# A change to a kernel

A Trainium2 kernel in raw Bass. Each change is traced through the code before it is run; then its result is given, and at the end why.

## The inputs

From the reference program:

~~~python
kernel_name = 'mk_prb_d1_jaxref_r8_7f5ccd'
~~~

The reference program's inputs, by name, type and shape:

~~~text
L0_attn_hidden_states: float32 [2, 1024, 512]
L0_attn_W_in: float32 [2048, 512]
L0_attn_conv_w: float32 [1024, 4]
L0_attn_conv_b: float32 [1024]
L0_attn_Wx: float32 [64, 1024]
L0_attn_dt_ln_w: float32 [32]
L0_attn_b_ln_w: float32 [16]
L0_attn_c_ln_w: float32 [16]
L0_attn_Wdt: float32 [1024, 32]
L0_attn_dt_bias: float32 [1024]
L0_attn_A: float32 [1024, 16]
L0_attn_D_param: float32 [1024]
L0_attn_W_out: float32 [512, 1024]
L0_ffn_W_gate: float16 [1792, 512]
L0_ffn_W_up: float16 [1792, 512]
L0_ffn_W_down: float16 [512, 1792]
~~~

## The kernel

This version passes the check below.

~~~python
from contextlib import ExitStack
import concourse.bass as bass
from concourse import mybir
F32 = mybir.dt.float32
F32R = mybir.dt.float32r
F16 = mybir.dt.float16
ALU = mybir.AluOpType
ACT = mybir.ActivationFunctionType
AX = mybir.AxisListType
P = 128
BATCH, SEQ, H = 2, 1024, 512
D, N, TAPS, R = 1024, 16, 4, 32
M = 1792
T = 512
HALVES = SEQ // T
CHUNKS = BATCH * HALVES
TT = T // P
HT = H // P
DT = D // P
MT = M // P
G = 2
Q = DT // G
ST = T // G
SB = ST // P
LN_EPS, RMS_EPS = 1e-5, 1e-6
SSM = R + 2 * N
UP = T + TAPS - 1
DTR = 3 * R
JOBS = (
    {0: [("GT", 0, 0, 3)], 1: [("YT", i, i, i) for i in range(4)], 2: [("WO", 0, 0, 3)], 3: [("WO", 1, 0, 3)],
     4: [("WO", 2, 0, 3)], 5: [("WO", 3, 0, 3)], 6: [("GT", 1, 0, 3)], 7: [("Z", i, i, i) for i in range(4)],
     **{8 + i: [("GT", 2 + i, 0, 3)] for i in range(6)},
     **{14 + j: [(kind, 2 * j + i, 2 * m + i, 2 * m + i) for m, kind in enumerate(("UD", "XT")) for i in range(2)]
        for j in range(2)}},
    {**{j: [("UT", j, 0, 3)] for j in range(DT)}, 8: [("SSM", 0, 0, 7)],
     10: [*(("YT", i, i, i) for i in range(4)), ("UD", 0, 3, 3)], 11: [("DTT", 0, 0, 0), ("WO", 0, 1, 3)],
     12: [("Z", i, i, i) for i in range(4)],
     **{13 + i: [("WO", 1 + i, 0, 2), ("UD", 1 + i, 3, 3)] for i in range(3)}},
)
ORDER = tuple([(kind, i) for n in range(N) for kind, i, _, _ in jobs.get(n, [])] for jobs in JOBS)
STEP_OF = tuple({(kind, i): n for n in range(N) for kind, i, _, _ in jobs.get(n, [])} for jobs in JOBS)
QUARTER_OF = tuple({(kind, i): n * Q + q for n in range(N) for kind, i, q, _ in jobs.get(n, [])} for jobs in JOBS)
SOFT_STEP = (8, 13)
RMS_STEP = 10
NORM_STEP = 9
def build(nc, x, w_in, conv_w, conv_b, w_x, dt_ln, b_ln, c_ln, w_dt, dt_bias, a_mat, d_par, w_out, w_gu, w_dn,
          b_rows, wdn_rows, out):
    with ExitStack() as ctx:
        def sb(name, shape, dt=F32):
            return ctx.enter_context(nc.sbuf_tensor(name, shape, dt))
        def bank(name):
            return ctx.enter_context(nc.psum_tensor(name, [P, 512], F32))
        def sem(name):
            return ctx.enter_context(nc.semaphore(name))
        wx = sb("wx", [P, DT, SSM])
        wdt = sb("wdt", [DTR, D], F32R)
        cw = sb("cw", [P, DT, TAPS])
        cb = sb("cb", [P, DT])
        dtb = sb("dtb", [P, DT])
        dpar = sb("dpar", [P, DT])
        amat = sb("amat", [P, DT, N])
        lnw = sb("lnw", [P, SSM])
        ident = sb("ident", [P, P])
        minus_half = sb("minus_half", [P, TT * 3])
        win = sb("win", [P, 2, HT, P])
        wgu = sb("wgu", [P, 2, 2, HT, P], F16)
        wdn = sb("wdn", [P, 2, H], F32R)
        wout = sb("wout", [P, Q, H])
        brow = sb("brow", [P, 2, T])
        xin = sb("xin", [P, TT, H])
        acc = sb("acc", [P, TT, H])
        yT = sb("yT", [P, G, TT, Q * P])
        cn = sb("cn", [P, TT, N])
        xnT = sb("xnT", [P, HT, T])
        xhi = sb("xhi", [P, HT, T], F16)
        xlo = sb("xlo", [P, HT, T], F16)
        u = sb("u", [P, DT, T])
        gate = sb("gate", [P, DT, T])
        delta = sb("delta", [P, G, Q, T])
        du = sb("du", [P, G, Q, T])
        h = sb("h", [P, 2, Q, T])
        b = sb("b", [P, 2, Q, T])
        shared = sb("shared", [P, 3 * T + 2 * UP])
        conv = shared[:, 0:3 * T].rearrange("p (s t) -> p s t", t=T)
        upad = shared[:, 3 * T:3 * T + 2 * UP].rearrange("p (s t) -> p s t", t=UP)
        sig = sb("sig", [P, 2, T])
        ud = sb("ud", [P, 2, T])
        state = sb("state", [P, 2, DT, N])
        carry = sb("carry", [P, 2, DT, TAPS - 1])
        stats = sb("stats", [P, TT, 6])
        meanvar = sb("meanvar", [P, TT, 2])
        veps = sb("veps", [P, TT])
        rstd = sb("rstd", [P, TT])
        nmr = sb("nmr", [P, TT])
        ssn = sb("ssn", [P, TT, SSM])
        ms = sb("ms", [P, TT, 3])
        mse = sb("mse", [P, TT, 3])
        rms = sb("rms", [P, TT, 3])
        dtT = sb("dtT", [DTR, T], F32R)
        th = sb("th", [P, ST])
        v = sb("v", [P, ST])
        hf = sb("hf", [P, 2, ST])
        hhi = sb("hhi", [P, 2, ST], F32R)
        hlo = sb("hlo", [P, 2, ST], F32R)
        xn = shared[:, 0:TT * H].rearrange("p (t h) -> p t h", h=H)
        ss, sq, sw = (shared[:, i * TT * SSM:(i + 1) * TT * SSM].rearrange("p (t k) -> p t k", k=SSM) for i in range(3))
        dts = shared[:, 3 * TT * SSM:3 * TT * SSM + TT * (DTR + N)].rearrange("p (t k) -> p t k", k=DTR + N)
        bT = shared[0:DTR + N, UP * 3:UP * 3 + T]
        wdt_raw, wdt_rounded = (gate[0:DTR, 2 * i:2 * i + 2].rearrange("p s t -> p (s t)") for i in range(2))
        wdn16 = yT[:].rearrange("p g t d -> p (g t d)").bitcast(F16)[:, 0:MT * H]
        HALF = MT // 2 * H
        wdn_stage = [z[:].rearrange("p g q t -> p (g q t)")[:, 0:HALF] for z in (delta, du)]
        pA = [bank(f"pA{i}") for i in range(2)]
        pT = [bank(f"pT{i}") for i in range(2)]
        pG = bank("pG")
        pO = [bank(f"pO{i}") for i in range(SB)]
        pX = bank("pX")
        s_const, s_wdn16, s_x = sem("consts_in"), sem("wdn16_in"), sem("x_in")
        s_win, s_gu, s_wd, s_brow = ([sem(f"{n}{i}") for i in range(2)] for n in ("win_in", "gu_in", "wdn_in", "brow_in"))
        s_wo, s_brows, s_out, s_stored = sem("wout_in"), sem("b_rows_stored"), sem("out_stored"), sem("wdn_stored")
        s_zeroed, s_ident, s_half, s_wdn, s_passed = (sem(n) for n in (
            "zeroed", "ident_done", "half_done", "wdn_rounded", "passed"))
        s_full, s_read = sem("side_bank_full"), sem("side_bank_read")
        s_stats, s_mv, s_veps, s_rstd, s_nmr, s_xn, s_xhi, s_xlo, s_acc = (sem(n) for n in (
            "stats", "meanvar", "veps", "rstd", "minus_mean_rstd", "xn", "x_high", "x_low", "acc_is_x"))
        s_head, s_upad, s_conv, s_tail, s_tanh_side, s_sig, s_silu = (sem(n) for n in (
            "upad_head", "upad_tile", "tap_added", "carry_kept", "side_tanh", "sigmoid", "silu"))
        s_ss, s_ms, s_mse, s_rms, s_sw, s_ssn, s_cn = (sem(n) for n in (
            "ss", "mean_squares", "ms_eps", "rms", "ss_weighted", "ss_normed", "c_kept"))
        s_dts, s_wdt = sem("dt_parts"), sem("w_dt_parts")
        s_relu, s_soft, s_ud = (sem(n) for n in ("z_relu", "soft", "u_d"))
        s_delta, s_du = ([sem(f"{n}_half{i}") for i in range(2)] for n in ("delta", "du"))
        s_b, s_keep, s_exp, s_scan, s_hT, s_stt = (sem(n) for n in (
            "b_done", "state_kept", "exp_done", "scan_done", "h_turned", "y_added"))
        s_up, s_tanh, s_v, s_hf, s_hhi, s_hlo, s_down, s_ffn = (sem(n) for n in (
            "up_done", "tanh_done", "v_done", "hf_done", "hhi_done", "hlo_done", "down_done", "ffn_added"))
        RING, ONE, BROW0 = 2, 1, 4
        N_SIDE = (len(ORDER[0]), len(ORDER[1]))
        def job(c, g, kind, i):
            return (c + 1) * sum(N_SIDE) + (N_SIDE[0] if g else 0) + ORDER[g].index((kind, i))
        def filled(k):
            return k + 1
        def emptied(k):
            return k + 1 + ONE
        def alone(c):
            return isinstance(c, int) and (c < 0 or c == CHUNKS)
        def bank_of(c, k):
            return (pX, pT[0])[k % 2] if alone(c) else pX
        def of_phase(ph, n, q=0, count=1):
            return ph * (N * count) + n * count + q + 1
        def unit(ph, n):
            return ph * MT + n + 1
        def silu(c, g, j):
            return (c + g) * (2 * DT) + (0 if g else DT) + j
        def phases(eng, phase):
            phase(-1, 0, False, False, False, True)
            phase(-1, 1, False, False, True, False)
            phase(0, 0, True, False, True, True)
            with eng.Fori(0, CHUNKS - 2) as c:
                phase(c, 1, True, True, True, False)
                phase(c + 1, 0, True, True, True, True)
            phase(CHUNKS - 2, 1, True, True, True, False)
            phase(CHUNKS - 1, 0, True, True, True, False)
            phase(CHUNKS - 1, 1, True, True, False, False)
            phase(CHUNKS, 0, False, True, False, False)
        def at_quarter(g, n, q):
            return [(kind, i, (m - n) * Q + q0, (m - n) * Q + q1) for m in range(n + 1)
                    for kind, i, q0, q1 in JOBS[g].get(m, []) if m * Q + q0 <= n * Q + q <= m * Q + q1]
        def missing(g, n, q, post, work, ahead):
            return [(kind, i) for m in range(N) for kind, i, _, last in JOBS[g].get(m, [])
                    if m * Q + last + 1 == n * Q + q and not does(kind, post, work, ahead)]
        def does(kind, post, work, ahead):
            return post if kind in ("YT", "WO") else ahead if kind == "XT" else work
        def ended(g, n, q, post, work, ahead):
            return [(kind, i) for m in range(N) for kind, i, _, last in JOBS[g].get(m, [])
                    if m * Q + last + 1 == n * Q + q and does(kind, post, work, ahead)]
        def scan_before(c, g):
            return not (isinstance(c, int) and c * G + g < 1)
        def make_delta(eng, p, pg, half):
            qs = slice(half * (Q // 2), (half + 1) * (Q // 2))
            eng.wait_ge(s_soft, p * 3 + 3)
            eng.tensor_tensor(delta[:, pg, qs], delta[:, pg, qs], du[:, pg, qs], ALU.add).then_inc(s_delta[half], 1)
        def make_du(eng, p, pg, half):
            lo = half * (Q // 2)
            eng.wait_ge(s_delta[half], p + 1)
            eng.tensor_tensor(du[:, pg, lo:lo + Q // 2], delta[:, pg, lo:lo + Q // 2],
                              u[:, pg * Q + lo:pg * Q + lo + Q // 2], ALU.mult).then_inc(s_du[half], 1)
        def plain(eng):
            eng.sem_inc(s_passed, 1)
        consts = [(wx[:], w_x), (cw[:], conv_w), (cb[:], conv_b), (dtb[:], dt_bias),
                  (dpar[:], d_par), (amat[:], a_mat), (lnw[:, 0:R], dt_ln.partition_broadcast(P)),
                  (lnw[:, R:R + N], b_ln.partition_broadcast(P)), (lnw[:, R + N:SSM], c_ln.partition_broadcast(P))]
        consts += [(wdt_raw[i * R:(i + 1) * R], w_dt) for i in range(3)]
        block = ctx.enter_context(nc.Block())
        @block.sync
        def _(sp):
            sp.dma_start(xin[:], x[0]).then_inc(s_x, 16)
            sp.dma_start(win[:, 0], w_in[0, 0]).then_inc(s_win[0], 16)
            for tile, dram in consts:
                sp.dma_start(tile, dram).then_inc(s_const, 16)
            sp.dma_start(wdn16, w_dn).then_inc(s_wdn16, 16)
            sp.sem_inc(s_out, 16)
            def load_win(c, g, j):
                k = silu(c, g, j)
                part = 0 if g else 1
                if not (isinstance(k, int) and k < 2):
                    before = (c, g, j - 2) if j >= 2 else (c, 0, j + DT - 2) if g else (c - 1, 1, j + DT - 2)
                    kind = "UT" if before[1] else "GT"
                    sp.wait_ge(s_full, filled(job(*before[:2], kind, before[2])))
                sp.dma_start(win[:, j % 2], w_in[j, part]).then_inc(s_win[j % 2], 16)
            def load_brow(c, g, n):
                ph = c * G + g
                sp.wait_ge(s_b, of_phase(ph, n - 2, 1, 2) + BROW0)
                sp.dma_start(brow[:, n % 2], b_rows[c, n].partition_broadcast(P)).then_inc(s_brow[n % 2], 16)
            def load_up(ph, n):
                sp.wait_ge(s_up, unit(ph, n - 2) + RING)
                sp.dma_start(wgu[:, n % 2], w_gu[n]).then_inc(s_gu[n % 2], 16)
            def load_down(ph, n):
                sp.wait_ge(s_down, unit(ph, n - 2) + RING)
                sp.dma_start(wdn[:, n % 2].bitcast(F32), wdn_rows[n]).then_inc(s_wd[n % 2], 16)
            def phase(c, g, scan, post, work, ahead):
                ph = c * G + g
                tiles = {STEP_OF[g][("UT" if g else "GT", j)]: j for j in range(DT)} if work else {}
                for n in range(-1, N):
                    if n == -1 and scan:
                        load_up(ph, 0)
                    if n == -1 and scan and ahead:
                        sp.wait_ge(s_xn, (c + 1) * TT)
                        plain(sp)
                        sp.dma_start(xin[:], x[c + 1]).then_inc(s_x, 16)
                    if n == -1 and post:
                        if not (isinstance(c, int) and (c, g) == (0, 1)):
                            sp.wait_ge(s_full, filled(job(c, 0, "WO", Q - 1) if g else job(c - 1, 1, "WO", Q - 1)))
                        first = 0 if g else Q
                        sp.dma_start(wout[:], w_out[:, first:first + Q]).then_inc(s_wo, 16)
                    if scan and n + 1 < N and n >= 0:
                        load_brow(c, g, n + 1)
                    if scan and 0 <= n and n + 1 < MT:
                        load_up(ph, n + 1)
                    if n >= 0 and n + 1 in tiles:
                        load_win(c, g, tiles[n + 1])
                    if scan and 0 <= n - 1 < MT:
                        if n == 1 and isinstance(ph, int) and ph == 0:
                            sp.wait_ge(s_stored, 32)
                        load_down(ph, n - 1)
                    if n == DT - 1 and isinstance(c, int) and (c, g) == (-1, 1):
                        sp.wait_ge(s_wdn, 2)
                        for i in range(2):
                            sp.dma_start(wdn_rows[i * (MT // 2):(i + 1) * (MT // 2)].rearrange("m p h -> p m h"),
                                         wdn_stage[i].rearrange("p (m h) -> p m h", h=H)).then_inc(s_stored, 16)
                    if n == STEP_OF[1][("DTT", 0)] + 1 and g == 1 and work:
                        sp.wait_ge(s_read, emptied(job(c, 1, "DTT", 0)))
                        sp.dma_start(b_rows[c + 1], bT[DTR:DTR + N]).then_inc(s_brows, 16)
                    if n == N - 1 and work:
                        if g == 1:
                            sp.wait_ge(s_brows, (c + 2) * 16)
                            plain(sp)
                        load_brow(*((c + 1, 0) if g else (c, 1)), 0)
                    if n == N - 1 and g == 0 and ahead and not (isinstance(c, int) and c < 0):
                        load_win(c, 1, 0)
                    if n == N - 1 and g == 1 and work:
                        load_win(c + 1, 0, 0)
                    if alone(c) and c == CHUNKS and n - 1 in range(2, 6):
                        t = n - 3
                        sp.wait_ge(s_read, emptied(job(c, 0, "WO", t)))
                        sp.dma_start(out[c - 1][:, t], acc[:, t]).then_inc(s_out, 16)
                    if post and g == 0 and not alone(c) and n == STEP_OF[0][("WO", Q - 1)] + 2:
                        sp.wait_ge(s_read, emptied(job(c, 0, "WO", Q - 1)))
                        sp.dma_start(out[c - 1], acc[:]).then_inc(s_out, 16)
                    if scan and g == 0 and n == STEP_OF[0][("WO", Q - 1)] + 4:
                        sp.wait_ge(s_out, (c + 1) * 16)
                        plain(sp)
                        sp.dma_start(acc[:], x[c]).then_inc(s_acc, 16)
                plain(sp)
            phases(sp, phase)
            sp.wait_ge(s_out, (CHUNKS + TT) * 16)
        @block.gpsimd
        def _(pool):
            pool.sem_inc(s_b, BROW0)
            pool.sem_inc(s_keep, RING)
            pool.sem_inc(s_silu, RING)
            pool.sem_inc(s_hlo, RING)
            pool.memset(ident[:], 0.0).then_inc(s_zeroed, 1)
            pool.memset(state[:], 0.0).then_inc(s_zeroed, 1)
            pool.memset(carry[:], 0.0).then_inc(s_zeroed, 1)
            pool.memset(minus_half[:], -0.5).then_inc(s_half, 1)
            pool.wait_ge(s_zeroed, 3)
            pool.affine_select(out=ident[:], in_=ident[:], compare_op=ALU.not_equal, fill=1.0, base=0,
                               pattern=[[-1, P]], channel_multiplier=1).then_inc(s_ident, 1)
            pool.wait_ge(s_half, 1)
            def make_b(c, g, n, half):
                ph = c * G + g
                if half == 0:
                    pool.wait_ge(s_brow[n % 2], (ph * (N // 2) + n // 2 + 1) * 16)
                qs = slice(half * (Q // 2), (half + 1) * (Q // 2))
                pool.tensor_tensor(b[:, n % 2, qs], du[:, g, qs], brow[:, n % 2].unsqueeze(1).broadcast_to([P, Q // 2, T]),
                                   ALU.mult).then_inc(s_b, 1)
            def keep_state(ph, g, n):
                pool.wait_ge(s_scan, of_phase(ph, n, Q - 1, Q) + RING)
                plain(pool)
                pool.tensor_copy(state[:, 1, g * Q:(g + 1) * Q, n:n + 1], h[:, n % 2, :, T - 1:T]).then_inc(s_keep, 1)
            def phase(c, g, scan, post, work, ahead):
                ph = c * G + g
                cc = c + 1
                def between(n):
                    if g == 1 and work:
                        j = n - STEP_OF[1][("UT", 0)]
                        if 0 < j <= DT:
                            pool.wait_ge(s_head, cc * DT + j)
                            pool.wait_ge(s_upad, cc * DT + j)
                            plain(pool)
                            pool.tensor_copy(carry[:, 1, j - 1], upad[:, (j - 1) % 2, T:UP]).then_inc(s_tail, 1)
                        if 0 <= j < DT:
                            if j == 0:
                                pool.wait_ge(s_full, filled(job(c, 0, "XT", HT - 1)))
                            if j >= 2:
                                pool.wait_ge(s_conv, (cc * DT + j - 1) * (TAPS - 1))
                            plain(pool)
                            pool.tensor_copy(upad[:, j % 2, 0:TAPS - 1], carry[:, cc % 2, j]).then_inc(s_head, 1)
                        if n == RMS_STEP:
                            pool.wait_ge(s_mse, (cc + 1) * 2)
                            pool.tensor_tensor(rms[:].rearrange("p t k -> p (t k)"),
                                               mse[:].rearrange("p t k -> p (t k)"), minus_half[:],
                                               ALU.pow).then_inc(s_rms, 1)
                        if 0 <= j - 2 < DT:
                            k = silu(c, 1, j - 2)
                            pool.wait_ge(s_sig, k + 1)
                            pool.tensor_tensor(u[:, j - 2], conv[:, (j - 2) % 3], sig[:, (j - 2) % 2], ALU.mult).then_inc(s_silu, 1)
                    if g == 0 and work:
                        for j in range(DT):
                            if STEP_OF[0][("GT", j)] == n - 2:
                                k = silu(c, 0, j)
                                pool.wait_ge(s_sig, k + 1)
                                pool.tensor_tensor(gate[:, j], gate[:, j], sig[:, j % 2], ALU.mult).then_inc(s_silu, 1)
                if scan_before(c, g):
                    keep_state(ph - 1, 1 - g, N - 1)
                for n in range(N):
                    if scan and n >= 1:
                        keep_state(ph, g, n - 1)
                    for half in range(2):
                        if half == 1:
                            between(n)
                            if ahead and n == NORM_STEP:
                                pool.wait_ge(s_veps, cc + 1)
                                pool.tensor_tensor(rstd[:], veps[:], minus_half[:, 0:TT], ALU.pow).then_inc(s_rstd, 1)
                        if n + 1 < N and scan:
                            make_b(c, g, n + 1, half)
                        if n + 1 == N and work:
                            pool.wait_ge(s_du[half], ph + 2)
                            make_b(*((c + 1, 0) if g else (c, 1)), 0, half)
                    if scan and 1 <= n <= MT:
                        pool.wait_ge(s_hhi, unit(ph, n - 1))
                        pool.wait_ge(s_down, unit(ph, n - 3) + RING)
                        pool.tensor_tensor(hlo[:, (n - 1) % 2], hf[:, (n - 1) % 2], hhi[:, (n - 1) % 2].bitcast(F32),
                                           ALU.subtract).then_inc(s_hlo, 1)
                    if scan and work and g == 1 and n == SOFT_STEP[1] + 1:
                        make_delta(pool, ph + 1, 0, 1)
                        make_du(pool, ph + 1, 0, 1)
                    if scan and work and g == 1 and n == N - 1:
                        pool.wait_ge(s_xhi, cc + 1)
                        pool.tensor_tensor(xlo[:, HT // 2:], xnT[:, HT // 2:], xhi[:, HT // 2:], ALU.subtract).then_inc(s_xlo, 1)
                plain(pool)
            phases(pool, phase)
        @block.scalar
        def _(act):
            act.sem_inc(s_read, ONE)
            def phase(c, g, scan, post, work, ahead):
                ph = c * G + g
                cc = c + 1
                nph, ng = ph + 1, 1 - g
                def empty(kind, i):
                    k = job(c, g, kind, i)
                    pX = bank_of(c, k)
                    act.wait_ge(s_full, filled(k))
                    if kind == "XT":
                        act.copy(xnT[:, i], pX[:]).then_inc(s_read, 1)
                    elif kind == "UT":
                        if i >= 2:
                            act.wait_ge(s_tail, cc * DT + i - 1)
                            act.wait_ge(s_conv, (cc * DT + i - 1) * (TAPS - 1))
                        if i >= 3:
                            act.wait_ge(s_silu, silu(c, 1, i - 3) + 1 + RING)
                        act.copy(upad[:, i % 2, TAPS - 1:UP], pX[:]).then_inc(s_read, 1)
                        act.wait_ge(s_read, emptied(k))
                        act.activation(conv[:, i % 3], upad[:, i % 2, TAPS - 1:UP], ACT.Identity, bias=cb[:, i:i + 1],
                                       scale=cw[:, i, TAPS - 1:TAPS]).then_inc(s_upad, 1)
                    elif kind == "GT":
                        act.copy(gate[:, i], pX[:]).then_inc(s_read, 1)
                    elif kind == "SSM":
                        act.copy(shared[:, 0:TT * SSM], pX[:, 0:TT * SSM]).then_inc(s_ss, 1)
                        act.activation(shared[:, TT * SSM:2 * TT * SSM], pX[:, 0:TT * SSM],
                                       ACT.Square).then_inc(s_read, 1)
                    elif kind == "DTT":
                        act.copy(dtT[:], pX[0:DTR, :])
                        act.copy(bT[DTR:DTR + N], pX[DTR:DTR + N, :]).then_inc(s_read, 1)
                    elif kind == "Z":
                        act.activation(du[:, ng, i], pX[:], ACT.Relu,
                                       bias=dtb[:, ng * Q + i:ng * Q + i + 1]).then_inc(s_relu, 1)
                        act.activation(delta[:, ng, i], pX[:], ACT.Abs,
                                       bias=dtb[:, ng * Q + i:ng * Q + i + 1]).then_inc(s_read, 1)
                    elif kind == "UD":
                        act.copy(yT[:, ng, :, i * P:(i + 1) * P],
                                 pX[:].rearrange("p (t d) -> p t d", d=P)).then_inc(s_read, 1)
                def skip(n, q):
                    for kind, i in missing(g, n, q, post, work, ahead):
                        act.wait_ge(s_full, filled(job(c, g, kind, i)))
                        act.wait_ge(s_read, emptied(job(c, g, kind, i) - 1))
                        act.sem_inc(s_read, 1)
                def decay(p, pg, n, q):
                    act.wait_ge(s_scan, of_phase(p, n, q - 2, Q) + RING)
                    j = pg * Q + q
                    act.activation(pA[q % 2][:], delta[:, pg, q], ACT.Exp, scale=amat[:, j, n:n + 1]).then_inc(s_exp, 1)
                def scale_u(i):
                    j = ng * Q + i
                    act.wait_ge(s_silu, (silu(c, 1, j) if g else silu(c - 1, 1, j)) + 1 + RING)
                    if i >= 2:
                        act.wait_ge(s_full, filled(job(c, g, "UD", i - 2)))
                    act.activation(ud[:, i % 2], u[:, j], ACT.Copy, scale=dpar[:, j:j + 1]).then_inc(s_ud, 1)
                for n in range(N):
                    if isinstance(c, int) and (c, g) == (-1, 1) and n == 0:
                        act.wait_ge(s_const, 16 * len(consts))
                    if isinstance(c, int) and (c, g) == (-1, 1) and n == STEP_OF[1][("UD", 0)]:
                        act.wait_ge(s_stored, 32)
                    for q in range(Q):
                        if scan and (n, q) != (N - 1, Q - 1):
                            decay(ph, g, n + (q + 1) // Q, (q + 1) % Q)
                        i = {STEP_OF[0][("GT", i)] + 1: i for i in range(DT)}.get(n) if g == 0 and work else None
                        if i is not None and q == 1:
                            act.wait_ge(s_silu, silu(c, 0, i) - 2 + 1 + RING)
                            act.wait_ge(s_read, emptied(job(c, 0, "GT", i)))
                            act.activation(sig[:, i % 2], gate[:, i], ACT.Tanh, scale=0.5).then_inc(s_tanh_side, 1)
                        if i is not None and q == 2:
                            act.wait_ge(s_tanh_side, silu(c, 0, i) + 1)
                            act.activation(sig[:, i % 2], sig[:, i % 2], ACT.Copy, scale=0.5, bias=0.5).then_inc(s_sig, 1)
                        if work and (n, q) == (N - 1, Q - 1):
                            for half in range(2):
                                act.wait_ge(s_delta[half], nph + 1)
                            decay(nph, ng, 0, 0)
                        if scan and q == 3 and n < MT:
                            act.wait_ge(s_up, unit(ph, n) + RING)
                            act.activation(th[:], pG[:, 0:ST], ACT.Tanh, scale=0.5).then_inc(s_tanh, 1)
                        if isinstance(c, int) and c < 0:
                            skip(n, q)
                        for kind, i in ended(g, n, q, post, work, ahead):
                            if kind not in ("YT", "WO"):
                                empty(kind, i)
                        if scan and q == 1 and 1 <= n <= MT:
                            act.wait_ge(s_hf, unit(ph, n - 1) + ONE)
                            act.wait_ge(s_down, unit(ph, n - 3) + RING)
                            act.copy(hhi[:, (n - 1) % 2], hf[:, (n - 1) % 2]).then_inc(s_hhi, 1)
                        if ahead and n == NORM_STEP + 1:
                            act.wait_ge(s_nmr, cc + 1)
                            act.activation(xn[:, q], xin[:, q], ACT.Identity, bias=nmr[:, q:q + 1],
                                           scale=rstd[:, q:q + 1]).then_inc(s_xn, 1)
                        if g == 1 and work and q < 2:
                            j = n - 2 - STEP_OF[1][("UT", 0)]
                            k = silu(c, 1, j)
                            if 0 <= j < DT and q == 0:
                                act.wait_ge(s_conv, (cc * DT + j + 1) * (TAPS - 1))
                                act.wait_ge(s_silu, k - 2 + 1 + RING)
                                act.activation(sig[:, j % 2], conv[:, j % 3], ACT.Tanh, scale=0.5).then_inc(s_tanh_side, 1)
                            if 0 <= j < DT and q == 1:
                                act.wait_ge(s_tanh_side, k + 1)
                                act.activation(sig[:, j % 2], sig[:, j % 2], ACT.Copy, scale=0.5, bias=0.5).then_inc(s_sig, 1)
                        if work and n == SOFT_STEP[g] and q < 2:
                            qs = slice(q * (Q // 2), (q + 1) * (Q // 2))
                            if q == 0:
                                act.wait_ge(s_read, emptied(job(c, g, "Z", Q - 1)))
                            act.activation(delta[:, ng, qs], delta[:, ng, qs], ACT.Exp, scale=-1.0).then_inc(s_soft, 1)
                        if work and (n, q) == (SOFT_STEP[g], 2):
                            act.wait_ge(s_soft, nph * 3 + 2)
                            act.activation(delta[:, ng], delta[:, ng], ACT.Ln, bias=1.0).then_inc(s_soft, 1)
                        if g == 1 and work and (n, q) == (N - 2 if scan else DT - 1, 3):
                            if scan:
                                act.wait_ge(s_up, unit(ph, MT - 1) + RING)
                            act.copy(xhi[:], xnT[:]).then_inc(s_xhi, 1)
                        for i in range(Q):
                            if work and n * Q + q + 2 == QUARTER_OF[g][("UD", i)]:
                                scale_u(i)
                if isinstance(c, int) and c < 0:
                    skip(N, 0)
                for kind, i in ended(g, N, 0, post, work, ahead):
                    empty(kind, i)
                plain(act)
            phases(act, phase)
        @block.vector
        def _(dve):
            for s, start in ((s_scan, RING), (s_stt, RING), (s_hf, ONE), (s_ffn, ONE)):
                dve.sem_inc(s, start)
            def prepare():
                dve.wait_ge(s_const, 16 * len(consts))
                dve.tensor_copy(wdt_rounded[2 * R:DTR].bitcast(F32R), wdt_raw[2 * R:DTR]).then_inc(s_wdt, 1)
                dve.tensor_copy(wdt[0:2 * R], wdt_raw[0:2 * R]).then_inc(s_wdt, 1)
                dve.wait_ge(s_wdt, 2)
                dve.tensor_tensor(wdt[2 * R:DTR], wdt_raw[2 * R:DTR], wdt_rounded[2 * R:DTR], ALU.subtract).then_inc(s_wdt, 1)
                dve.wait_ge(s_wdn16, 16)
                for i in range(2):
                    dve.tensor_copy(wdn_stage[i], wdn16[:, i * HALF:(i + 1) * HALF]).then_inc(s_wdn, 1)
            def phase(c, g, scan, post, work, ahead):
                ph = c * G + g
                cc = c + 1
                nph, ng = ph + 1, 1 - g
                def add_y(p, pg, n, t):
                    dve.wait_ge(s_hT, of_phase(p, n, t, TT))
                    dve.scalar_tensor_tensor(yT[:, pg, t], pT[t % 2][:], cn[:, t, n:n + 1], yT[:, pg, t],
                                             ALU.mult, ALU.add).then_inc(s_stt, 1)
                def empty(kind, i):
                    k = job(c, g, kind, i)
                    pX = bank_of(c, k)
                    if kind == "YT":
                        j = ng * Q + i
                        dve.wait_ge(s_full, filled(k))
                        dve.wait_ge(s_silu, (silu(c, 0, j) if g else silu(c - 1, 0, j)) + 1 + RING)
                        dve.tensor_tensor(gate[:, j], pX[:], gate[:, j], ALU.mult).then_inc(s_read, 1)
                    elif kind == "WO":
                        dve.wait_ge(s_full, filled(k))
                        if i == 0:
                            dve.wait_ge(s_ffn, ph * SB + ONE)
                        dve.tensor_tensor(acc[:, i], acc[:, i], pX[:], ALU.add).then_inc(s_read, 1)
                def rms_sums():
                    parts = [(0, R), (R, R + N), (R + N, SSM)]
                    dve.wait_ge(s_ss, cc + 1)
                    dve.wait_ge(s_read, emptied(job(c, g, "SSM", 0)))
                    for i, (lo, hi) in enumerate(parts):
                        dve.tensor_reduce(ms[:, :, i:i + 1], sq[:, :, lo:hi], AX.X, ALU.add).then_inc(s_ms, 1)
                    dve.tensor_tensor(sw[:], ss[:], lnw[:].unsqueeze(1).broadcast_to([P, TT, SSM]),
                                      ALU.mult).then_inc(s_sw, 1)
                    dve.wait_ge(s_ms, (cc + 1) * 3)
                    dve.tensor_scalar(mse[:, :, 0:1], ms[:, :, 0:1], 1.0 / R, RMS_EPS, ALU.mult, ALU.add).then_inc(s_mse, 1)
                    dve.tensor_scalar(mse[:, :, 1:3], ms[:, :, 1:3], 1.0 / N, RMS_EPS, ALU.mult, ALU.add).then_inc(s_mse, 1)
                def rms_norms():
                    parts = [(0, R), (R, R + N), (R + N, SSM)]
                    dve.wait_ge(s_rms, cc + 1)
                    dve.wait_ge(s_sw, cc + 1)
                    for i, (lo, hi) in enumerate(parts):
                        to = dts[:, :, DTR:DTR + N] if i == 1 else ssn[:, :, lo:hi]
                        dve.tensor_tensor(to, sw[:, :, lo:hi],
                                          rms[:, :, i:i + 1].broadcast_to([P, TT, hi - lo]), ALU.mult).then_inc(s_ssn, 1)
                    dve.wait_ge(s_ssn, cc * 3 + 1)
                    dve.tensor_copy(dts[:, :, 0:R].bitcast(F32R), ssn[:, :, 0:R]).then_inc(s_dts, 1)
                    dve.tensor_copy(dts[:, :, 2 * R:DTR].bitcast(F32R), ssn[:, :, 0:R]).then_inc(s_dts, 1)
                    dve.wait_ge(s_dts, cc * 3 + 1)
                    dve.tensor_tensor(dts[:, :, R:2 * R], ssn[:, :, 0:R], dts[:, :, 0:R], ALU.subtract).then_inc(s_dts, 1)
                if isinstance(c, int) and (c, g) == (-1, 1):
                    prepare()
                for n in range(N):
                    if ahead and n == NORM_STEP:
                        dve.wait_ge(s_x, (cc + 1) * 16)
                        for t in range(TT):
                            dve.bn_stats(stats[:, t], xin[:, t]).then_inc(s_stats, 1)
                        for t in range(TT):
                            dve.wait_ge(s_stats, cc * TT + t + 1)
                            plain(dve)
                            dve.bn_aggr(meanvar[:, t], stats[:, t]).then_inc(s_mv, 1)
                        dve.wait_ge(s_mv, (cc + 1) * TT)
                        dve.tensor_scalar(veps[:], meanvar[:, :, 1], LN_EPS, None, ALU.add).then_inc(s_veps, 1)
                    for q in range(Q):
                        if scan:
                            if q == 0:
                                dve.wait_ge(s_keep, of_phase(ph, n - 2) + RING)
                            if q % 2 == 0:
                                dve.wait_ge(s_b, of_phase(ph, n, q // 2, 2) + BROW0)
                            dve.wait_ge(s_exp, of_phase(ph, n, q, Q))
                            j = g * Q + q
                            dve.tensor_tensor_scan(h[:, n % 2, q], pA[q % 2][:], b[:, n % 2, q],
                                                   state[:, c % HALVES, j, n:n + 1], ALU.mult, ALU.add).then_inc(s_scan, 1)
                        if scan and 1 <= n <= MT and q == 0:
                            dve.wait_ge(s_tanh, unit(ph, n - 1))
                            dve.scalar_tensor_tensor(v[:], th[:], 1.0, pG[:, ST:2 * ST], ALU.add, ALU.mult).then_inc(s_v, 1)
                        if n == 0 and scan_before(c, g):
                            add_y(ph - 1, 1 - g, N - 1, q)
                        if n >= 1 and scan:
                            if n == 1 and q == 0:
                                dve.wait_ge(s_cn, c + 1)
                                dve.wait_ge(s_read, emptied(job(c - 1, 1, "UD", Q - 1) if g == 0 else job(c, 0, "UD", Q - 1)))
                            add_y(ph, g, n - 1, q)
                        if scan and 1 <= n <= MT and q == 0:
                            dve.wait_ge(s_v, unit(ph, n - 1))
                            dve.wait_ge(s_hlo, unit(ph, n - 3) + RING)
                            dve.scalar_tensor_tensor(hf[:, (n - 1) % 2], pG[:, 0:ST], 0.5, v[:],
                                                     ALU.mult, ALU.mult).then_inc(s_hf, 1)
                        if isinstance(c, int) and c == CHUNKS:
                            for kind, i in missing(g, n, q, post, work, ahead):
                                dve.wait_ge(s_full, filled(job(c, g, kind, i)))
                                dve.wait_ge(s_read, emptied(job(c, g, kind, i) - 1))
                                dve.sem_inc(s_read, 1)
                        for kind, i in ended(g, n, q, post, work, ahead):
                            empty(kind, i)
                        if ahead and n == NORM_STEP and q == 3:
                            dve.wait_ge(s_rstd, cc + 1)
                            dve.scalar_tensor_tensor(nmr[:], meanvar[:, :, 0], -1.0, rstd[:], ALU.mult, ALU.mult).then_inc(s_nmr, 1)
                        if g == 1 and work:
                            j = n - 1 - STEP_OF[1][("UT", 0)]
                            if 0 <= j < DT and q >= 1:
                                if q == 1:
                                    dve.wait_ge(s_head, cc * DT + j + 1)
                                    dve.wait_ge(s_upad, cc * DT + j + 1)
                                else:
                                    dve.wait_ge(s_conv, (cc * DT + j) * (TAPS - 1) + q - 1)
                                dve.scalar_tensor_tensor(conv[:, j % 3], upad[:, j % 2, q - 1:q - 1 + T], cw[:, j, q - 1:q],
                                                         conv[:, j % 3], ALU.mult, ALU.add).then_inc(s_conv, 1)
                            if n == RMS_STEP and q == 1:
                                rms_sums()
                            if n == RMS_STEP and q == 3:
                                rms_norms()
                            if (n, q) == (N - 1 if scan else DT, 0):
                                dve.wait_ge(s_xhi, cc + 1)
                                for ks in [slice(0, HT // 2)] + ([] if scan else [slice(HT // 2, HT)]):
                                    dve.tensor_tensor(xlo[:, ks], xnT[:, ks], xhi[:, ks], ALU.subtract).then_inc(s_xlo, 1)
                        if work and g == 0 and 0 <= n - SOFT_STEP[0] - 2 < 4 and q == 2:
                            what, half = divmod(n - SOFT_STEP[0] - 2, 2)
                            if what == 0:
                                make_delta(dve, nph, 1, half)
                            else:
                                make_du(dve, nph, 1, half)
                        if work and g == 1 and (n, q) == (SOFT_STEP[1] + 1, 0):
                            for half in range(1 if scan else 2):
                                make_delta(dve, nph, 0, half)
                                make_du(dve, nph, 0, half)
                    if scan and g == 0 and n == 0:
                        dve.wait_ge(s_stt, of_phase(ph - 1, N - 1, TT - 1, TT) + RING)
                        dve.wait_ge(s_ssn, (c + 1) * 3)
                        plain(dve)
                        dve.tensor_copy(cn[:], ssn[:, :, R + N:SSM]).then_inc(s_cn, 1)
                if scan:
                    dve.wait_ge(s_down, unit(ph, MT - 1) + RING)
                    dve.wait_ge(s_acc, (c + 1) * 16)
                    if g == 1:
                        dve.wait_ge(s_read, emptied(job(c, 1, "WO", Q - 1)))
                    for t in range(SB):
                        dve.tensor_tensor(acc[:, g * SB + t], acc[:, g * SB + t], pO[t][:], ALU.add).then_inc(s_ffn, 1)
                plain(dve)
            phases(dve, phase)
        @block.tensor
        def _(pe):
            pe.sem_inc(s_up, RING)
            pe.sem_inc(s_down, RING)
            pe.wait_ge(s_ident, 1)
            def phase(c, g, scan, post, work, ahead):
                ph = c * G + g
                cc = c + 1
                ng = 1 - g
                def turn_h(p, n, t):
                    if t == 0:
                        pe.wait_ge(s_scan, of_phase(p, n, Q - 1, Q) + RING)
                    pe.wait_ge(s_stt, of_phase(p, n, t - 2, TT) + RING)
                    for q in range(Q):
                        last = pe.transpose(pT[t % 2][:, q * P:(q + 1) * P], h[:, n % 2, q, t * P:(t + 1) * P], ident[:])
                    last.then_inc(s_hT, 1)
                def up(n, part):
                    if part == 0:
                        pe.wait_ge(s_gu[n % 2], (ph * (MT // 2) + n // 2 + 1) * 16)
                        pe.wait_ge(s_hf, unit(ph, n - 1) + ONE)
                    for k in range(HT):
                        for xx in (xhi, xlo):
                            last = pe.matmul(pG[:, part * ST:(part + 1) * ST], wgu[:, n % 2, part, k],
                                             xx[:, k, g * ST:(g + 1) * ST], start=(k == 0 and xx is xhi),
                                             stop=(k == HT - 1 and xx is xlo))
                    if part == 1:
                        last.then_inc(s_up, 1)
                def down(n):
                    if n == 0:
                        pe.wait_ge(s_ffn, ph * SB + ONE)
                    pe.wait_ge(s_wd[n % 2], (ph * (MT // 2) + n // 2 + 1) * 16)
                    pe.wait_ge(s_hlo, unit(ph, n) + RING)
                    for t in range(SB):
                        for hh in (hhi, hlo):
                            last = pe.matmul(pO[t][:], hh[:, n % 2, t * P:(t + 1) * P], wdn[:, n % 2],
                                             start=(n == 0 and hh is hhi), stop=(n == MT - 1 and hh is hlo))
                    last.then_inc(s_down, 1)
                def side(kind, i, k, part, parts):
                    first, last = part == 0, None
                    pX = bank_of(c, k)
                    if kind in ("UT", "GT"):
                        if first and kind == "UT" and i == 0:
                            pe.wait_ge(s_read, emptied(job(c, 0, "XT", HT - 1)))
                        if first:
                            pe.wait_ge(s_win[i % 2], (silu(c, g, i) // 2 + 1) * 16)
                        for m in range(HT * part // parts, HT * (part + 1) // parts):
                            last = pe.matmul(pX[:], win[:, i % 2, m], xnT[:, m], start=(m == 0), stop=(m == HT - 1))
                    elif kind == "WO":
                        if first and i == 0:
                            pe.wait_ge(s_read, emptied(job(c, g, "YT", Q - 1)))
                            pe.wait_ge(s_wo, ph * 16)
                        for m in range(Q * part // parts, Q * (part + 1) // parts):
                            last = pe.matmul(pX[:], gate[:, ng * Q + m, i * P:(i + 1) * P], wout[:, m],
                                             start=(m == 0), stop=(m == Q - 1))
                    elif kind == "SSM":
                        for m in range(DT * part // parts, DT * (part + 1) // parts):
                            pe.wait_ge(s_silu, silu(c, 1, m) + 1 + RING)
                            for t in range(TT):
                                last = pe.matmul(pX[:, t * SSM:(t + 1) * SSM], u[:, m, t * P:(t + 1) * P], wx[:, m],
                                                 start=(m == 0 and t == 0), stop=(m == DT - 1 and t == TT - 1))
                    elif kind == "Z":
                        if g == 1 and i == 0:
                            pe.wait_ge(s_read, emptied(job(c, 1, "DTT", 0)))
                        j = ng * Q + i
                        last = pe.matmul(pX[:], wdt[:, j * P:(j + 1) * P], dtT[:],
                                         start=True, stop=True)
                    else:
                        if kind == "XT" and i == 0:
                            pe.wait_ge(s_xn, (cc + 1) * TT)
                        if kind == "YT" and i == 0:
                            pe.wait_ge(s_stt, of_phase(ph - 1, N - 1, TT - 1, TT) + RING)
                        if kind == "UD":
                            pe.wait_ge(s_ud, (ph + 1) * Q + i + 1)
                        if kind == "DTT":
                            pe.wait_ge(s_ssn, (cc + 1) * 3)
                            pe.wait_ge(s_dts, (cc + 1) * 3)
                        plain(pe)
                        for t in range(TT):
                            ts = slice(t * P, (t + 1) * P)
                            if kind == "XT":
                                last = pe.transpose(pX[:, ts], xn[:, t, i * P:(i + 1) * P], ident[:])
                            elif kind == "YT":
                                last = pe.transpose(pX[:, ts], yT[:, ng, t, i * P:(i + 1) * P], ident[:])
                            elif kind == "UD":
                                last = pe.transpose(pX[:, ts], ud[:, i % 2, ts], ident[:])
                            elif kind == "DTT":
                                last = pe.transpose(pX[0:DTR + N, ts], dts[:, t], ident[:])
                    if part == parts - 1:
                        last.then_inc(s_full, 1)
                if isinstance(c, int) and (c, g) == (-1, 1):
                    pe.wait_ge(s_const, 16 * len(consts))
                    pe.wait_ge(s_wdt, 3)
                if isinstance(c, int) and (c, g) == (0, 0):
                    pe.wait_ge(s_read, emptied(job(0, 0, "GT", 0) - 1))
                for n in range(N):
                    for q in range(Q):
                        if n == 0 and scan_before(c, g) and q < 3:
                            turn_h(ph - 1, N - 1, q + 1)
                        if n >= 1 and scan and q < 3:
                            turn_h(ph, n - 1, q + 1)
                        if scan and q == 3:
                            turn_h(ph, n, 0)
                        if scan:
                            if q == 0 and 2 <= n < MT + 2:
                                down(n - 2)
                            if q == 1 and n == 0:
                                pe.wait_ge(s_xlo, (c + 1) * 2)
                            if 1 <= q <= 2 and n < MT:
                                up(n, q - 1)
                        for kind, i, q0, q1 in at_quarter(g, n, q):
                            if q0 <= q <= q1:
                                k = job(c, g, kind, i)
                                if q == q0 and not alone(c):
                                    pe.wait_ge(s_read, emptied(k - 1))
                                if q == q0 and alone(c) and k >= 2:
                                    pe.wait_ge(s_read, emptied(k - 2))
                                if does(kind, post, work, ahead):
                                    side(kind, i, k, q - q0, q1 - q0 + 1)
                                elif q == q1:
                                    if alone(c) and k >= 1:
                                        pe.wait_ge(s_full, filled(k - 1))
                                    pe.sem_inc(s_full, 1)
                                    if not alone(c):
                                        pe.sem_inc(s_read, 1)
                plain(pe)
            phases(pe, phase)
def kernel(**inputs):
    import numpy as np
    import concourse.bacc as bacc
    from concourse.bass_utils import run_bass_kernel_spmd as run
    a = {k.replace("L0_", ""): np.asarray(v) for k, v in inputs.items()}
    def tiles(w, n):
        return w.reshape(n, P, -1).transpose(1, 0, 2)
    w_in = a["attn_W_in"].reshape(2, DT, P, HT, P).transpose(1, 0, 4, 3, 2)
    w_gu = np.stack([a["ffn_W_gate"], a["ffn_W_up"]]).reshape(2, MT, P, HT, P).transpose(1, 4, 0, 3, 2)
    arrays = {
        "x": a["attn_hidden_states"].reshape(CHUNKS, TT, P, H).transpose(0, 2, 1, 3),
        "w_in": w_in,
        "conv_w": tiles(a["attn_conv_w"], DT),
        "conv_b": a["attn_conv_b"].reshape(DT, P).T,
        "w_x": tiles(a["attn_Wx"].T, DT),
        "dt_ln": a["attn_dt_ln_w"], "b_ln": a["attn_b_ln_w"], "c_ln": a["attn_c_ln_w"],
        "w_dt": a["attn_Wdt"].T,
        "dt_bias": a["attn_dt_bias"].reshape(DT, P).T,
        "a_mat": tiles(a["attn_A"], DT),
        "d_par": a["attn_D_param"].reshape(DT, P).T,
        "w_out": tiles(a["attn_W_out"].T, DT),
        "w_gu": w_gu,
        "w_dn": tiles(a["ffn_W_down"].T, MT).reshape(P, MT * H),
    }
    arrays = {k: np.ascontiguousarray(v) for k, v in arrays.items()}
    nc = bacc.Bacc("TRN2", target_bir_lowering=False, num_devices=1)
    aps = {k: nc.dram_tensor(k, v.shape, mybir.dt.from_np(v.dtype), kind="ExternalInput").ap()
           for k, v in arrays.items()}
    aps["b_rows"] = nc.dram_tensor("b_rows", (CHUNKS, N, T), F32, kind="Internal").ap()
    aps["wdn_rows"] = nc.dram_tensor("wdn_rows", (MT, P, H), F32, kind="Internal").ap()
    aps["out"] = nc.dram_tensor("out", (CHUNKS, P, TT, H), F32, kind="ExternalOutput").ap()
    build(nc, **aps)
    got = run(nc, [arrays], core_ids=[0]).results[0]["out"]
    return got.transpose(0, 2, 1, 3).reshape(BATCH, SEQ, H)
~~~

## The check

Each version is built for the chip and then run in the instruction-level simulator with its race detector on. The run must end, and the outputs must be finite and agree with the reference within bounds. A version can fail by a data race, a semaphore race, a deadlock, NaN or inf, wrong values, a read of memory that it has not written, or a refusal by the build. The simulator fills memory that was never written with NaN and refuses most reads of bytes that still belong to an earlier tile.

## Change 1, to the kernel above

~~~diff
--- before.py
+++ after.py
@@ -33,9 +33,9 @@
      **{14 + j: [(kind, 2 * j + i, 2 * m + i, 2 * m + i) for m, kind in enumerate(("UD", "XT")) for i in range(2)]
         for j in range(2)}},
     {**{j: [("UT", j, 0, 3)] for j in range(DT)}, 8: [("SSM", 0, 0, 7)],
-     10: [*(("YT", i, i, i) for i in range(4)), ("UD", 0, 3, 3)], 11: [("DTT", 0, 0, 0), ("WO", 0, 1, 3)],
-     12: [("Z", i, i, i) for i in range(4)],
-     **{13 + i: [("WO", 1 + i, 0, 2), ("UD", 1 + i, 3, 3)] for i in range(3)}},
+     10: [("YT", i, i, i) for i in range(4)], 11: [("DTT", 0, 0, 0), *(("Z", i, i + 1, i + 1) for i in range(3))],
+     12: [("Z", 3, 0, 0), ("WO", 0, 1, 3)], 13: [("WO", 1, 0, 2), ("UD", 0, 3, 3)],
+     14: [("WO", 2, 0, 2), ("UD", 1, 3, 3)], 15: [("WO", 3, 0, 2), ("UD", 2, 3, 3), ("UD", 3, 3, 3)]},
 )
 ORDER = tuple([(kind, i) for n in range(N) for kind, i, _, _ in jobs.get(n, [])] for jobs in JOBS)
 STEP_OF = tuple({(kind, i): n for n in range(N) for kind, i, _, _ in jobs.get(n, [])} for jobs in JOBS)
@@ -419,7 +419,7 @@
                 for n in range(N):
                     if isinstance(c, int) and (c, g) == (-1, 1) and n == 0:
                         act.wait_ge(s_const, 16 * len(consts))
-                    if isinstance(c, int) and (c, g) == (-1, 1) and n == STEP_OF[1][("UD", 0)]:
+                    if isinstance(c, int) and (c, g) == (-1, 1) and n == STEP_OF[1][("Z", 0)]:
                         act.wait_ge(s_stored, 32)
                     for q in range(Q):
                         if scan and (n, q) != (N - 1, Q - 1):
~~~

### Trace

1. Hunk 1 alters `JOBS[1]`. YT stays at step 10. DTT stays at 11 q0. Z0..Z2 move to 11 q1..q3 and Z3 to 12 q0. WO0 moves from 11 to 12 (q1..q3). UD0..UD3 move from 10, 13, 14, 15 to 13, 14, 15, 15, all at q3. Touched: bank `pX` (with `pT[0]` in lone phases), `s_full`, `s_read`, `s_ud`, `ud`, `yT`, `delta`, `du`. Hunk 2 ties the `s_stored` wait to Z0's step, 11 instead of 10.

2. Counts: 8 UT, 1 SSM, 4 YT, 1 DTT, 4 Z, 4 WO and 4 UD make 26, as before. Job numbers stay dense, and the per-phase offset does not move. The final order is WO1, UD0, WO2, UD1, WO3, UD2, UD3. Ending quarters, in order from DTT, are 45, 46, 47, 48, 49, 52, 55, 56, 59, 60, 63, 64, 64, so evacuation order equals fill order.

3. Can DTT to Z to WO0 block? PE at 11 q0 waits for YT3's evacuation, which DVE performs at 11 q0. That point needs only scan(11,0) and h turned by PE at 10 q3. Act empties DTT at 11 q1, and Z0 at PE 11 q1 waits on `emptied(job(c, 1, "DTT", 0))`, so `dtT` is complete. Z3 is emptied at act 12 q1. Before it stands `decay(12, 2)`, which needs scan(12,0). The `hhi` wait follows the evacuation, so nothing there leads back to PE's later 12 q1 work.

4. Does an earlier Z overwrite live `delta[:, 0]` or `du[:, 0]`? The g=1 phase scans with half 1. The last Pool read of `du[:, 0]` made b for step 15 of the preceding phase. Its `s_b` gated those scans, and act's `act.wait_ge(s_scan, ...)` has passed them. `delta[:, 0]` was last read by act itself, in exps whose `s_exp` those scans waited for, so act's `s_scan` wait covers these reads too. Exp at step 13 waits on `emptied(job(c, g, "Z", Q - 1))`, now met sooner.

5. Phase (-1,1): `wdn_stage` lies in `delta` and `du` until the sync DMA stores it. Act now waits `act.wait_ge(s_stored, 32)` at the top of step 11, while the first Z write is at 11 q2. `yT` holds `wdn16`, but its first UD write comes at 14 q0. Those copies precede `s_wdn`, the store and the wait. The sync queue issues the store at n = 7 with no dependence on act's step 11.

6. `scale_u` fires two quarters ahead: 53, 57, 61, 61. At 15 q1 it runs for i = 2 and then i = 3. Slot 0 waits for `filled(UD0)`, PE 13 q3; slot 1 waits for `filled(UD1)`, PE 14 q3. Both old reads are therefore finished. `s_ud` rises in order, and PE waits `(ph + 1) * Q + i + 1`, so UD2 and UD3 read their own slots.

7. Two jobs share 15 q3. Does PE's UD3 wait close a cycle? Outside the lone phases it needs UD2 emptied, which act does only after its step loop via `ended(g, N, 0, ...)`. Act must first pass 15 q3, whose next-phase decay needs `s_delta` (step 14 on Pool and DVE) and scans. Those scans need exps already issued. PE's UD2 needs WO3 emptied, done by DVE at 15 q3 after `add_y(14,3)`, whose h was turned at PE 15 q2. Act then empties UD2, PE fills UD3, and act empties UD3.

8. In lone phase (-1,1), UD2 waits for UD1 emptied and UD3 for WO3, skipped by act at 15 q3. UD2 and UD3 take different banks. Phase (0,0) starts with `emptied(job(0, 0, "GT", 0) - 1)`, which is UD3, so `pT[0]` is free before any turn.

9. Does UD overwrite `yT[:, 0]` before YT reads it, or after new sums begin? All four YT transposes precede UD0 on PE, and act writes only after UD's `s_full`. The next phase's DVE waits at n = 1 for `emptied(job(c - 1, 1, "UD", Q - 1))`; its n = 0 additions go to the other half.

10. In phase (CHUNKS-1, 1), work is false. PE increments `s_full` and `s_read` for DTT, Z and UD after `emptied(k - 1)`, so those increments cannot overtake DVE's WO evacuations. UD2's skip waits for WO3, and the two final skips are consecutive. Phase CHUNKS then finds the same parity and a settled count.

11. WO0 moved one step: `gate` is ready after YT3, and `wout` reload still waits for WO3, whose place is unchanged. The b-row DMA still hangs on DTT at 11.

12. No fault stands. The riskiest point is the doubled UD at 15 q3: slot reuse is closed by `act.wait_ge(s_full, filled(job(c, g, "UD", i - 2)))`, and the bank by `pe.wait_ge(s_read, emptied(k - 1))`. The forecast is a pass.

Verdict before the run: it passes the check (chance of passing: 92 in 100).

### Result

The version passed the check.

## Why change 1 passed

A near version failed with a data race:

~~~text
RaceCondition: Single-core race (core 0)
WRITE(du) without proper synchronization with prior op READ(du) that updates wdn_stored to 32, but this WRITE only waited on wdn_stored >= 0. The prior op is SDMA packets on HWDGE queue of SP (qSPDynamicHW) engines 0,1,2,3,4,5,6,7,8,9,10,11,12,13,14,15 (#23 on engine 0).
Prior Instruction I-84 :  SP DMACopy out=[dt.float32@wdn_rows_set+458752:[[512, 128], [65536, 7], [1, 512]]] in=[dt.float32@du_set:[[4096, 128], [512, 7], [1, 512]]] queue=qSPDynamicHW mode=Copy oob_is_err=True cce_op=AluOpType.bypass single_packet=False ant_dge_precooked=True  update:S[wdn_stored]+=16
[cut]
~~~

From that version to this one:

~~~diff
--- before.py
+++ after.py
@@ -420,5 +420,5 @@
                     if isinstance(c, int) and (c, g) == (-1, 1) and n == 0:
                         act.wait_ge(s_const, 16 * len(consts))
-                    if isinstance(c, int) and (c, g) == (-1, 1) and n == STEP_OF[1][("UD", 0)]:
+                    if isinstance(c, int) and (c, g) == (-1, 1) and n == STEP_OF[1][("Z", 0)]:
                         act.wait_ge(s_stored, 32)
                     for q in range(Q):
~~~

The place most easily broken is the set-up phase (-1, 1). There `wdn_stage` aliases `delta` and `du`, and two SP DMAs still read those bytes while storing `wdn_rows`. Change 1 moves Z0 from step 12 to step 11, q1. Act evacuates it at 11 q2, with Relu into `du[:, 0, 0]` and Abs into `delta[:, 0, 0]`. UD0, which used to key the wait, moves from step 10 to 13.

What keeps it right is the second hunk: `n == STEP_OF[1][("Z", 0)]` puts `act.wait_ge(s_stored, 32)` at the top of step 11. Both DMAs add 16, so 32 means both stores have finished reading.

The near version differs only in that line. With `("UD", 0)` the wait would fall at step 13, after all four Z evacuations. Its message reports a write of `du` that waited on `wdn_stored >= 0` against I-84's read of `du`. The writer is cut; likely it is the Relu of a Z job. `wdn_stage[1]` covers elements 0 to 3583 of each `du` row, and `du[:, 0]` is 0 to 2047. In the kernel before the change UD0 at step 10 preceded Z at 12, so the same wait protected both.

The rule comes from the code and the message; the skill's DMA page agrees that only the full completion count shows all data landed.

On a chip. No chip run of this version is shown, and a pass in the simulator leaves that open.

The trace in hindsight. The forecast was right. Step 5 decided it: wait at the top of step 11, first Z write at 11 q2, store issued at n = 7. Step 3 is false at "needs only scan(11,0) and h turned by PE at 10 q3": before that evacuation DVE also waits on `s_tanh`, `s_v` and `s_hlo`, and YT3 itself waits on `s_full` and `s_silu`. Those are met by earlier steps or, for `s_v`, by DVE's own instruction earlier in 11 q0, so its conclusion stands. The recounts in steps 2 and 6 (26 jobs; quarters 45 to 64; 53, 57, 61, 61) hold. Step 12 named the doubled UD as riskiest, while the near failure lay in step 5's wait. The pass settles, for the simulator, the cycle doubts of steps 3, 7, 8 and 10 and the reuse doubts of steps 4, 6 and 9.

To carry over. When a job schedule is reordered and a wait is placed by one job's step, list every job whose writes that wait protects, and check that it still precedes the earliest of them, above all where a buffer doubles as DMA staging.
